# A change to a kernel

A Trainium2 kernel in raw Bass. Each change is traced through the code before it is run; then its result is given, and at the end why.

## The inputs

From the reference program:

~~~python
kernel_name = 'mk_prb_d1_jaxref_r4_63e233'
~~~

The reference program's inputs, by name, type and shape:

~~~text
L0_attn_hidden_states: float32 [8, 1024, 256]
L0_attn_Wq: float32 [256, 256]
L0_attn_Wk: float32 [256, 256]
L0_attn_Wv: float32 [256, 256]
L0_attn_Wo: float32 [256, 256]
L0_ffn_wqkv: float32 [2, 256, 1536]
L0_ffn_q_scale: float32 [2, 64]
L0_ffn_k_scale: float32 [2, 64]
L0_ffn_wo: float32 [2, 512, 256]
L0_ffn_ln_g: float32 [2, 256]
L0_ffn_ln_b: float32 [2, 256]
L0_ffn_w1: float32 [2, 256, 1364]
L0_ffn_b1: float32 [2, 1364]
L0_ffn_w2: float32 [2, 682, 256]
L0_ffn_b2: float32 [2, 256]
~~~

## The kernel

This version passes the check below. Parts that the changes do not touch are left out, as marked.

~~~python
# ... lines 1 to 4 stand in the diff
F32 = mybir.dt.float32
BF16 = mybir.dt.bfloat16
ALU = mybir.AluOpType
ACT = mybir.ActivationFunctionType
AX = mybir.AxisListType.X
P = 128
DIM = 256
KC = DIM // P
TILES = 8
SEQ = P * TILES
# ... lines 15 to 20 stand in the diff
SW = SLOTS * TD
PAST = TILES // 2
FORMS = P + VP
# ... lines 24 to 27 left out
LAYERS, HEADS, HD = 2, 8, 64
INNER = HEADS * HD
# ... lines 30 to 36 left out
ENDS = GATE_ROW + FLAST
UPW = 2 * FULL + ENDS
# ... lines 39 to 47 stand in the diff
            return ctx.enter_context(nc.semaphore("t_" + name))
        ps = ctx.enter_context(nc.psum_tensor("t_ps", [P, 8, 512], F32))
# ... lines 50 to 60 stand in the diff
        own_s = sb("own_s", [P, P + 1])
        zero_s = sb("zero_s", [P, 1])
        krows = sb("krows", [P, GROUPS, PAST, GH, TD])
        ksum = sb("ksum", [P, PAST * GH])
        xs = early_s[:, 0:TILES * DIM].rearrange("p (t d) -> p t d", d=DIM)
        xn = sb("xn", [P, TILES, DIM])
# ... lines 67 to 77 left out
        rest_w = space[:, PAST * GH * FORMS:PAST * GH * FORMS + 512]
# ... lines 79 to 81 left out
        state_rest = small[:, FORMS + P:FORMS + 2 * P]
        rest = sb("rest", [P, 2, 512])
# ... lines 84 to 100 stand in the diff
        rstd_ready = sem("rstd_ready")
        xn_ready = sem("xn_ready")
# ... lines 103 to 127 left out
        before_ready = sem("before_ready")
        score_ps = sem("score_ps")
# ... lines 130 to 146 stand in the diff
        CONST_IN = 16 * len(consts)
# ... lines 148 to 155 stand in the diff
        NU = len(UNITS)
        SQUARES = NU - 1
# ... lines 158 to 173 left out
        def _(sp):
            def load(b):
                sp.dma_start(xs[:, :, :], x[b].rearrange("(t p) d -> p t d", p=P)).then_inc(x_in, 16)
            def read_den(b, g):
                sp.wait_ge(yT_ready, 2 * (b * GROUPS + g) + 2)
                sp.dma_start(den_flat[:, :], yT[ONE[g % 2]:P:VP, g, :]).then_inc(den_in, 16)
            def write_den(b, g):
                sp.wait_ge(den_inverse, b * GROUPS + g + 1)
                if g >= 1:
                    sp.wait_ge(y_group, b * (GROUPS - 1) + g)
                elif b >= 1:
                    sp.wait_ge(y_ready, b * TILES)
                sp.dma_start(den[ONE[g % 2]:P:VP, :], den_flat[:, :]).then_inc(den_out, 16)
            def store_xn(b):
                sp.wait_ge(xn_ready, b * TILES + TILES)
                sp.dma_start(xn_d[b].rearrange("(t p) d -> p t d", p=P), xn[:, :, :]).then_inc(xn_stored, 16)
            def store_xnT(b):
                sp.wait_ge(xnT_ready, b * TILES + TILES)
# ... lines 192 to 198 stand in the diff
                    for i in range(2):
                        sp.wait_ge(qkT_in[i], 16 * 2 * SLOTS * (2 * b))
                sp.wait_ge(low, b * BLOCKS + m + 1)
                sp.dma_start(parts_d[a, :, row:row + P, col:col + 512].rearrange("s r n -> r s n"), parts[:, m % PARTS, :, :])\
# ... lines 203 to 212 left out
            def heads(b):
                if b == 0:
                    sp.wait_ge(ones_set, 6 + 2 * TH)
# ... lines 216 to 228 left out
            for b in range(B):
                for g in range(GROUPS - 1):
                    if g + 2 < GROUPS:
                        load_heads(b, g + 2)
                    if b == B - 1 and g == GROUPS - 2:
                        sp.wait_ge(xn_ready, B * TILES)
                        sp.wait_ge(xnT_stored, 16 * B)
                        sp.wait_ge(xn_stored, 16 * B)
                        sp.wait_ge(stored, 16 * (B - 1))
                        for dst, src, landed in first:
# ... lines 239 to 253 stand in the diff
            sp.wait_ge(stored, 16 * (B - 1))
            sp.wait_ge(xnT_stored, 16 * B)
        @block.gpsimd
        def _(pool):
# ... lines 258 to 262 left out
            g.memset(den[:, :], 1.0).then_inc(ones_set, 1)
            g.memset(bsum[:, :, :], 0.0).then_inc(ones_set, 1)
            pool.wait_ge(ones_set, 5)
            for h in range(TH):
                one = ONE[h // GH % 2]
                g.memset(vals[:, :, h, one:one + 1], 1.0).then_inc(ones_set, 1)
                g.memset(bsum[:, h, one:one + 1], float(P)).then_inc(ones_set, 1)
# ... lines 270 to 277 left out
            def normalise(b, n):
                pool.wait_ge(spread, SPREADS * b + 2 * n + 2)
                for c in range(0, SEQ, PIECE):
                    last = g.tensor_tensor(yT[:, n, c:c + PIECE], yT[:, n, c:c + PIECE], den[:, c:c + PIECE], ALU.mult)
                last.then_inc(y_group, 1)
            def add_pair(b):
                pool.wait_ge(y_group, b * (GROUPS - 1) + 2)
                for c in range(0, SEQ, PIECE):
                    last = g.tensor_tensor(yT[:, 1, c:c + PIECE], yT[:, 0, c:c + PIECE], yT[:, 1, c:c + PIECE], ALU.add)
                last.then_inc(y_pair, 1)
            def pairs(b, group):
# ... lines 289 to 301 left out
                g.tensor_tensor(psi[:, :, o:o + TD // 2], k[:, :, 0:TD:2], k[:, :, 1:TD:2], ALU.mult).then_inc(pairs_ready, 1)
            def attention(b):
                pairs(b, 0)
                pairs(b, 1)
                if b + 1 < B:
                    root(b + 1)
                pairs(b, 2)
# ... lines 309 to 316 stand in the diff
                attention(b)
                if b + 1 < B:
                    split(b + 1)
        @block.vector
        def _(dve):
# ... lines 322 to 333 left out
            def layer_norm(b, t):
# ... lines 335 to 338 left out
                v.scalar_tensor_tensor(xn[:, t, :], xs[:, t, :], mv[:, t, 0:1], rstd[:, t:t + 1].to_broadcast([P, DIM]),
                                       ALU.subtract, ALU.mult).then_inc(xn_ready, 1)
            def invert_den(b, g):
                dve.wait_ge(den_in, 16 * (b * GROUPS + g + 1))
                v.reciprocal(den_flat[:, :], den_flat[:, :]).then_inc(den_inverse, 1)
            def spread_den(b, g):
                dve.wait_ge(den_out, 16 * (b * GROUPS + g + 1))
                v.stream_shuffle(den[:, :], den[:, :], [ONE[g % 2]] * 32).then_inc(spread, 1)
            def keep_den(b, g):
                dve.wait_ge(spread, SPREADS * b + 2 * g + 1)
                v.tensor_scalar_mul(den[:, :], den[:, :], keep_s[:, g % 2:g % 2 + 1]).then_inc(spread, 1)
            def normalise(b, t):
                g, cols = GROUPS - 1, slice(t * P, (t + 1) * P)
                i, odd = b * TILES + t, g % 2
                if t == 0:
                    dve.wait_ge(y_group, b * (GROUPS - 1) + g)
                    dve.wait_ge(spread, SPREADS * (b + 1))
                v.scalar_tensor_tensor(yT[:, g, cols], yT[:, g, cols], keep_s[:, odd:odd + 1], den[:, cols], ALU.mult, ALU.mult)\
                    .then_inc(y_tile, 1)
                dve.wait_ge(y_tile, i + 1)
                v.tensor_tensor(yT[:, g, cols], yT[:, g - 1, cols], yT[:, g, cols], ALU.add).then_inc(y_ready, 1)
# ... lines 360 to 387 left out
            def attention(b, following):
# ... lines 389 to 415 left out
                def other_rows(g):
# ... lines 417 to 431 left out
                    v.tensor_scalar(psi[:, :, ROW_ONE:FORMS], ksum[:, :].unsqueeze(2).to_broadcast([P, PAST * GH, FORMS - ROW_ONE]),
                                    -1.0 / (FORMS - ROW_ONE), 3.0 / (FORMS - ROW_ONE), ALU.mult, ALU.add).then_inc(ksum_ready, 1)
                    dve.wait_ge(ksum_ready, 4 * group + 4)
                    v.tensor_tensor(squares, squares, k, ALU.mult).then_inc(psi_rest, 1)
                for g in range(GROUPS):
# ... lines 437 to 465 left out
                    if g >= 1:
                        invert_den(b, g - 1)
                add_before(GROUPS - 1, 1)
# ... lines 469 to 476 stand in the diff
                for t in range(2 * quarter, 2 * quarter + 2):
                    for l in range(LAYERS):
                        v.tensor_tensor(rot[:, t, l].rearrange("p a b d -> p (a b d)"), rot[:, t, l].rearrange("p a b d -> p (a b d)"),
                                        qks_s[:, l].rearrange("p a b d -> p (a b d)"), ALU.mult)
# ... lines 481 to 487 left out
            for b in range(B - 1):
# ... lines 489 to 498 stand in the diff
            act.wait_ge(const_in, CONST_IN)
            a.activation(forms_s[:, :], rest[0:SW, 0, 0:FORMS], ACT.Copy).then_inc(forms_set, 1)
            act.wait_ge(forms_set, 1)
            act.wait_ge(ones_set, 5 + 2 * TH)
            def copy_xT(b, t):
# ... lines 504 to 506 left out
                a.activation(xnT[:, :, 1 + t * P:1 + (t + 1) * P], ps[:, 2 + t % 2, 0:KC * P].rearrange("p (c n) -> p c n", c=KC),
                             ACT.Copy).then_inc(xnT_ready, 1)
            def copy_v(b, t):
                act.wait_ge(v_ps, b * TILES + t + 1)
                if t < PAST:
                    a.activation(krows[:, :, t, :, :], ps[:, 6 + t % 2, TH * TD:2 * TH * TD].rearrange("p (g h d) -> p g h d", h=GH, d=TD),
                                 ACT.Copy).then_inc(krows_ready, 1)
# ... lines 514 to 517 left out
            def copy_out(b, t):
                if t == 0 and b >= 1:
                    act.wait_ge(stored, 16 * b)
                act.wait_ge(ao_ps, b * TILES + t + 1)
                a.activation(ao[:, t, :], ps[:, t % 2, 0:DIM], ACT.Copy).then_inc(ao_ready, 1)
            def copy_high(b, m):
# ... lines 524 to 530 left out
                a.activation(parts[:, m % PARTS, 0, :], ps[:, block_bank(m), :], ACT.Copy).then_inc(high, 1)
            def copy_mid(b, m):
                act.wait_ge(rest_ready, b * BLOCKS + m + 1)
                a.activation(parts[:, m % PARTS, 1, :], rest[:, m % 2, :], ACT.Copy).then_inc(mid, 1)
# ... lines 535 to 583 left out
            def attention(b):
                first = b * GROUPS * AS
                for n in range(GROUPS * NU):
# ... lines 587 to 591 left out
                    if kind == "rest":
                        if n // NU == 0:
                            act.wait_ge(parts_out[1], 16 * (BLOCKS // 2) * (b + 1))
                        if first + s >= AS:
                            act.wait_ge(pv_done, first + s - AS + 1)
# ... lines 597 to 599 left out
                    else:
                        if pair == 0 and first + s >= RING:
                            act.wait_ge(pv_done, first + s - RING + 1)
# ... lines 603 to 608 left out
            for b in range(B - 1):
# ... lines 610 to 617 stand in the diff
            pe.wait_ge(const_in, CONST_IN)
# ... lines 619 to 644 left out
            def out_project(b, t):
                if t == 0:
                    pe.wait_ge(y_pair, b + 1)
                pe.wait_ge(y_ready, b * TILES + t + 1)
                if t >= 2:
                    pe.wait_ge(ao_ready, b * TILES + t - 1)
                for n in range(GROUPS // 2):
                    last = mm(ps[:, t % 2, 0:DIM], yT[:, 2 * n + 1, t * P:(t + 1) * P], wo_s[:, n, :], start=(n == 0), stop=(n == GROUPS // 2 - 1))
                last.then_inc(ao_ps, 1)
# ... lines 654 to 685 left out
            def attention(b):
# ... lines 687 to 743 left out
                def attend(g, i):
# ... lines 745 to 747 left out
                    if i < 2 and g >= 1:
                        pe.wait_ge(yT_ready, 2 * (group - 1) + i + 1)
# ... lines 750 to 783 left out
            for b in range(B - 1):
# ... lines 785 to 792 stand in the diff
        u[f, i] = u[f, j] = 1.0
    for i in range(TD):
        u[ROW_SQUARES + i, i] = u[ROW_LINEAR + i, i] = 1.0
    forms = np.zeros((SLOTS, TD, FORMS), np.float32)
    for part in range(3):
        forms[Q_SLOTS.index(part)] = u.T
# ... lines 799 to 802 left out
    return forms.reshape(SW, FORMS), own
def taylor_constants():
# ... lines 805 to 807 left out
    earlier = 16.0 * ((t[:, None] < t[None, :]) & (t[:, None] // PAST == t[None, :] // PAST))
# ... lines 809 to 815 stand in the diff
        def sem(name):
            return ctx.enter_context(nc.semaphore("f_" + name))
# ... lines 818 to 821 left out
        ps = ctx.enter_context(nc.psum_tensor("f_ps", [P, 8, 512], F32))
# ... lines 823 to 828 stand in the diff
        w2_s = sb("w2_s", [P, LAYERS, FB, DIM])
        ln_s = sb("ln_s", [P, LAYERS, 2, KC])
        mhalf = sb("f_mhalf", [P, 2 * HEADS])
        def per_thread(name, shape):
            return [[sb(f"{name}{s}{l}", shape) for l in range(LAYERS)] for s in range(2)]
# ... lines 834 to 841 stand in the diff
        yout = per_stream("yout", [P, DIM])
        xb = per_stream("xb", [P, DIM])
        qk = sb("qk", [P, 2 * HEADS, HD])
        sq = sb("sq", [P, 2 * HEADS, HD])
        cosine = sb("cosine", [P, 2 * HEADS, HD])
        turned = sb("turned", [P, 2 * HEADS, HD])
# ... lines 848 to 926 left out
        x2_ready = sem("x2_ready")
# ... lines 928 to 933 stand in the diff
        ROUNDS = PAIRS * TILES
        SLOTS = 4 * ROUNDS
        block = ctx.enter_context(nc.Block())
# ... lines 937 to 970 left out
        def _(sp):
            def rows_of(s, it):
                return slice(it * P + s * PAIRS * SEQ, it * P + s * PAIRS * SEQ + P)
            def load_xn(s, it):
                sp.dma_start(xin[s][:, :], xn_rows[rows_of(s, it), :]).then_inc(xn_in[s], 16)
            def load_hT(s, it):
                t = it % TILES * P
                rows = xnT_d[s * PAIRS + it // TILES]
                sp.dma_start(hT[s][0][:, 0:P], rows[1, :, t:t + P]).then_inc(hT_in[s], 16)
# ... lines 980 to 986 stand in the diff
                n, s, l, it = step
                sp.wait_ge(x1_ready, n + 1)
                sp.dma_start(xsh[s][l][1:113, :], x1[s][l][0:112, P:DIM]).then_inc(shifted[s][l], 16)
                sp.dma_start(xsh[s][l][113:P, :], x1[s][l][112:P - 1, P:DIM]).then_inc(shifted[s][l], 16)
            def keep_k(step):
                n, s, l, it = step
                sp.wait_ge(score_ps, 4 * n + 4)
                sp.dma_start(kT[s][l][:, :, 0:P], kT[s][l][:, :, P:2 * P]).then_inc(k_kept[s][l], 16)
            def keep_v(step):
                n, s, l, it = step
                sp.wait_ge(oT_ps, n + 1)
                sp.dma_start(vw[s][l][0:HALF, MIDDLE, :], vw[s][l][HALF:P, OWN, :]).then_inc(v_kept[s][l], 16)
                sp.dma_start(vw[s][l][0:HALF, OLDEST, :], vw[s][l][0:HALF, OWN, :]).then_inc(v_kept[s][l], 16)
                sp.dma_start(vw[s][l][HALF:P, OLDEST, :], vw[s][l][0:HALF, OWN, :]).then_inc(v_kept[s][l], 16)
            def place_v(step):
                n, s, l, it = step
                sp.wait_ge(v_ready, n + 1)
                sp.dma_start(vw[s][l][HALF:P, MIDDLE, :], vw[s][l][0:HALF, OWN, :]).then_inc(v_placed[s][l], 16)
                sp.dma_start(vw[s][l][0:HALF, NEWEST, :], vw[s][l][HALF:P, OWN, :]).then_inc(v_placed[s][l], 16)
# ... lines 1006 to 1010 left out
            def store(step):
# ... lines 1012 to 1017 stand in the diff
                    shift(nrm)
# ... lines 1019 to 1031 left out
                    load_hT(cur[1], cur[3] + 1)
                if ffn and ffn[2] == 1:
# ... lines 1034 to 1046 stand in the diff
        def _(pool):
            g = nc.gpsimd
# ... lines 1049 to 1054 left out
            def zero_thread(s, l):
                g.memset(kT[s][l][:, :, 0:P], 0.0).then_inc(zeroed, 1)
                g.memset(vw[s][l][0:HALF, MIDDLE, :], 0.0).then_inc(zeroed, 1)
# ... lines 1058 to 1063 stand in the diff
                g.tensor_tensor(rstd[:, :], ve[:, :], mhalf[:, 0:1], ALU.pow).then_inc(rstd_ready, 1)
            def turn(step, a, ready, rotated, done):
                n, s, l, it = step
                heads = slice(a * HEADS, a * HEADS + HEADS)
# ... lines 1068 to 1070 left out
                for half in range(2):
                    f, z = slice(half * 32, half * 32 + 32), slice(32 - half * 32, 64 - half * 32)
                    sines = rot[:, it % TILES:it % TILES + 1, l, 1, a, f].to_broadcast([P, HEADS, 32])
                    g.tensor_tensor(turned[:, heads, f], qk[:, heads, z], sines, ALU.mult).then_inc(done, 1)
            def norm_k(step):
# ... lines 1076 to 1079 left out
                g.tensor_tensor(rnorm[:, HEADS:], ssq[:, HEADS:], mhalf[:, HEADS:], ALU.pow).then_inc(knorm_ready, 1)
            def norm_q(step):
# ... lines 1082 to 1085 left out
                g.tensor_tensor(rnorm[:, :HEADS], ssq[:, :HEADS], mhalf[:, :HEADS], ALU.pow).then_inc(qnorm_ready, 1)
            def residual(step):
                n, s, l, it = step
                pool.wait_ge(res_in[s], 32 * it + 32)
                g.tensor_tensor(xres[s][:, 0, :], xres[s][:, 0, :], xres[s][:, 1, :], ALU.add).then_inc(xb_ready[s], 1)
                pool.wait_ge(xb_ready[s], 2 * it + 1)
                pool.wait_ge(x1_ready, n + 1)
                g.tensor_tensor(xb[s][:, :], xres[s][:, 0, :], x1[s][l][:, 0:DIM], ALU.add).then_inc(xb_ready[s], 1)
            def slot(nxt, cur, att, nrm, ffn):
                if cur:
                    turn(cur, 1, k_ready, k_rotated, k_turned)
# ... lines 1097 to 1114 stand in the diff
                dve.wait_ge(ready, n + 1)
                table = rot[:, it % TILES:it % TILES + 1, l, 0, a, :].to_broadcast([P, HEADS, HD])
                v.tensor_tensor(cosine[:, heads, :], qk[:, heads, :], table, ALU.mult).then_inc(done, 1)
            def squares(step, a, sq_ready, normed, summed, done):
                n, s, l, it = step
                heads = slice(a * HEADS, a * HEADS + HEADS)
# ... lines 1121 to 1126 left out
            def rotate(step, a, cosd, turned_by, done):
# ... lines 1128 to 1131 left out
                v.tensor_tensor(qk[:, heads, :], cosine[:, heads, :], turned[:, heads, :], ALU.add).then_inc(done, 1)
            def unit_k(step):
# ... lines 1134 to 1136 left out
                v.tensor_tensor(qk[:, HEADS:, :], qk[:, HEADS:, :], rnorm[:, HEADS:].unsqueeze(2).to_broadcast([P, HEADS, HD]),
                                ALU.mult).then_inc(k_unit, 1)
# ... lines 1139 to 1153 left out
            def normalise(step, q):
                n, s, l, it = step
                four = slice(4 * q, 4 * q + 4)
                dve.wait_ge(exped, 4 * n + 2 * q + 2)
                v.reciprocal(rsum[:, four], psum[:, four]).then_inc(rsum_ready, 1)
                dve.wait_ge(rsum_ready, 2 * n + q + 1)
                for h in range(4 * q, 4 * q + 4):
                    last = v.tensor_scalar_mul(chances(h), chances(h), rsum[:, h:h + 1])
                    if h % 2:
                        last.then_inc(prob, 1)
# ... lines 1164 to 1198 left out
            def gated(step):
                n, s, l, it = step
                for j in range(FB):
# ... lines 1202 to 1204 left out
                    v.scalar_tensor_tensor(act_u[0:rows, j, :], ps[0:rows, UP[j // 2], (j % 2) * 256:(j % 2) * 256 + P],
                                           b1_s[0:rows, l, 0, j:j + 1], act_u[0:rows, j, :], ALU.add, ALU.mult).then_inc(u_ready, 1)
            def add_ffn(step):
                n, s, l, it = step
                if l == 0:
                    dve.wait_ge(down_ps, n + 1)
                    v.tensor_tensor(xmid[s][:, it % 2, :], ps[:, DOWN, 0:DIM], x1[s][l][:, 0:DIM], ALU.add).then_inc(x2_ready, 1)
                else:
# ... lines 1213 to 1216 left out
                    v.tensor_tensor(yout[s][:, :], ps[:, DOWN, 0:DIM], xb[s][:, :], ALU.add).then_inc(x2_ready, 1)
            def slot(nxt, cur, att, nrm, ffn):
                if nrm:
                    add_attention(nrm)
                if att:
                    normalise(att, 0)
                if cur:
                    cosines(cur, 1, k_ready, k_cosd)
                if att:
# ... lines 1226 to 1231 stand in the diff
                    row_statistics(nrm)
                if ffn:
# ... lines 1234 to 1237 left out
                    rotate(cur, 0, q_cosd, q_turned, q_rotated)
                if nrm:
# ... lines 1240 to 1250 stand in the diff
            a = nc.scalar
            act.wait_ge(edges_zero, EDGES)
            def copy_hT(step):
# ... lines 1254 to 1256 left out
                a.activation(hT[s][l][:, 0:1], hT[s][l][:, P:P + 1], ACT.Copy, scale=mask_of(it)[:, 2 * P:2 * P + 1]).then_inc(edge[s][l], 1)
                act.wait_ge(edge[s][l], it + 1)
                act.wait_ge(xT_ps, 2 * it + s + 1)
                a.activation(hT[s][l][:, 1:1 + 2 * P], ps[:, XT, 0:2 * P], ACT.Copy).then_inc(hT_ready, 1)
            def copy_part(step, i, b, part_ps, ready):
                n, s, l, it = step
                act.wait_ge(part_ps, n + 1)
                a.activation(qk[:, i * HEADS:i * HEADS + HEADS, :].rearrange("p h d -> p (h d)"), ps[:, b, :], ACT.Copy).then_inc(ready, 1)
# ... lines 1265 to 1271 left out
            def copy_v(step):
# ... lines 1273 to 1276 left out
                a.activation(vw[s][l][:, OWN, :], ps[:, V, :], ACT.Copy).then_inc(v_ready, 1)
            def copy_kT(step):
# ... lines 1279 to 1282 left out
                a.activation(kT[s][l][:, :, P:2 * P], ps[:, KT, :].rearrange("p (c n) -> p c n", n=P), ACT.Copy).then_inc(kT_ready, 1)
            def copy_qT(step):
                n, s, l, it = step
                act.wait_ge(qT_ps, n + 1)
                a.activation(qT[:, :, :], ps[:, QT, :].rearrange("p (c n) -> p c n", n=P), ACT.Copy).then_inc(qT_ready, 1)
# ... lines 1288 to 1294 left out
            def copy_pT(step):
                n, s, l, it = step
                for i in range(3):
                    act.wait_ge(pT_ps, 3 * n + i + 1)
                    a.activation(pT[:, 4 * i:4 * i + 4, :].rearrange("p a n -> p (a n)"), ps[:, i, :], ACT.Copy).then_inc(pT_ready, 1)
            def copy_oT(step):
                n, s, l, it = step
                act.wait_ge(oT_ps, n + 1)
                a.activation(oT[:, :, :].rearrange("p (z y) n -> p y z n", y=2),
                             ps[:, OT:OT + 2, 0:2 * P].rearrange("p y (z n) -> p y z n", n=P), ACT.Copy).then_inc(oT_ready, 1)
            def gelus(step):
# ... lines 1306 to 1308 left out
                for j in range(FB):
# ... lines 1310 to 1314 left out
                    else:
                        last = a.activation(act_u[0:FLAST, j, :], ps[GATE_ROW:GATE_ROW + FLAST, UP[j // 2], 256:256 + P], ACT.Gelu,
# ... lines 1317 to 1322 stand in the diff
                        exps(att, p)
                if cur:
                    copy_part(cur, 1, K, k_ps, k_ready)
                if att:
                    exps(att, 3)
                if cur:
# ... lines 1329 to 1340 stand in the diff
                    a.activation(primed_s[:, :], mhalf[:, 0:1], ACT.Exp)
                if att:
# ... lines 1343 to 1347 left out
        def _(pe):
            mm, tr = nc.tensor.matmul, nc.tensor.transpose
            def x_T(step):
# ... lines 1351 to 1355 left out
                tr(ps[:, XT, P:2 * P], xmid[s][:, it % 2, 0:P], id_s[:, :]).then_inc(xT_ps, 1)
            def project(step, i, b, done):
                n, s, l, it = step
                if l == 0:
                    pe.wait_ge(hT_in[s], 32 * it + 32)
# ... lines 1361 to 1403 left out
            def prob_T(step):
                n, s, l, it = step
                pe.wait_ge(masked, 4 * n + 4)
                for h in range(HEADS):
                    if h % 2 == 0:
                        pe.wait_ge(prob, 4 * n + h // 2 + 1)
                    last = tr(ps[:, h // 4, (h % 4) * P:(h % 4 + 1) * P], pr[:, h // 4 * 2 + h % 2, h // 2 % 2 * 2 * P:h // 2 % 2 * 2 * P + P], id_s[:, :])
                    if h % 4 == 3:
                        last.then_inc(pT_ps, 1)
                for p in range(HEADS // 2):
                    last = tr(ps[:, 2, p * P:(p + 1) * P], pr[:, p, P:2 * P], id_s[:, :])
# ... lines 1415 to 1420 stand in the diff
                    return slice(h % 2 * HD, h % 2 * HD + HD), OT + h // 2 % 2, h // 4 * P
                for h in range(HEADS):
# ... lines 1423 to 1439 left out
            def out_project(step):
                n, s, l, it = step
                if n == 0:
                    pe.wait_ge(wo_in, 16)
                pe.wait_ge(oT_ready, n + 1)
                for c in range(INNER // P):
                    last = mm(ps[:, WO, 0:DIM], oT[:, c, :], wo_s[:, l, c, :], start=(c == 0), stop=(c == INNER // P - 1))
                last.then_inc(wo_ps, 1)
# ... lines 1448 to 1453 left out
            def up(step, cur, nrm):
# ... lines 1455 to 1470 left out
                for c in range(KC):
                    last = mm(ps[0:ENDS, UP[2], 256:256 + P], w1_s[:, l, c, 2 * FULL:UPW], hnT[:, c, :], start=(c == 0), stop=(c == KC - 1))
                last.then_inc(up_ps, 1)
            def down(step):
                n, s, l, it = step
                for j in range(FB):
# ... lines 1477 to 1488 stand in the diff
                    pe.wait_ge(q_ready, cur[0] + 1)
# ... lines 1490 to 1495 stand in the diff
                    pe.wait_ge(k_unit, cur[0] + 1)
# ... lines 1497 to 1534 left out
def program(nc, B, d, xn_d, attn_d, parts_d, xnT_d, out):
    with ExitStack() as ctx:
# ... lines 1537 to 1547 stand in the diff
        hT_0 = [early_s[:, s * EDGE:(s + 1) * EDGE] for s in range(2)]
        xin = [early_s[:, XIN + s * DIM:XIN + (s + 1) * DIM] for s in range(2)]
        xres = [early_s[:, XRES + 2 * s * DIM:XRES + 2 * (s + 1) * DIM].rearrange("p (a d) -> p a d", d=DIM) for s in range(2)]
        first = []
        for s in range(2):
            b = s * (B // 2)
            first += [(hT_0[s][:, 0:P], xnT_d[b][1, :, 0:P], hT_in[s]), (hT_0[s][:, P + 1:EDGE], xnT_d[b][0, :, 1:1 + P], hT_in[s]),
                      (xin[s][:, :], xn_d[b, 0:P, :], xn_in[s]),
                      (xres[s][:, 0, :], d["x"][b, 0:P, :], res_in[s]), (xres[s][:, 1, :], attn_d[b, 0:P, :], res_in[s])]
# ... lines 1557 to 1566 stand in the diff
    import concourse.bacc as _bacc
    from concourse.bass_utils import run_bass_kernel_spmd as _run
    a = {k: np.asarray(v) for k, v in inputs.items()}
    x = a["L0_attn_hidden_states"]
    B = x.shape[0]
# ... lines 1572 to 1611 left out
    xn_d = nc.dram_tensor("xn_dram", x.shape, F32).ap()
    attn_d = nc.dram_tensor("attn_dram", x.shape, F32).ap()
    parts_d = nc.dram_tensor("parts_dram", (2, 3, TH * TD, SEQ), BF16).ap()
    xnT_d = nc.dram_tensor("xnT_dram", (B, KC, P, 1 + SEQ), F32).ap()
    program(nc, B, d, xn_d, attn_d, parts_d, xnT_d, out)
    return _run(nc, [arrays], core_ids=[0]).results[0]["out_dram"]
~~~

## The check

Each version is built for the chip and then run in the instruction-level simulator with its race detector on. The run must end, and the outputs must be finite and agree with the reference within bounds. A version can fail by a data race, a semaphore race, a deadlock, NaN or inf, wrong values, a read of memory that it has not written, or a refusal by the build. The simulator fills memory that was never written with NaN and refuses most reads of bytes that still belong to an earlier tile.

## Change 1, to the kernel above

~~~diff
--- before.py
+++ after.py
@@ -1,4 +1,5 @@
 from contextlib import ExitStack
+from dataclasses import dataclass
 import numpy as np
 import concourse.bass as bass
 from concourse import mybir
@@ -15,6 +16,8 @@
 TH, TD = 16, 16
 GROUPS, GH = 4, 4
 VP = 32
+PIECE = SEQ // 4
+SPREADS = 2 * (GROUPS - 1) + 1
 VALUES = (slice(0, TD), slice(TD, VP))
 ONE = (TD, 0)
 SLOTS = 6
@@ -39,9 +42,34 @@
 LN_EPS = 1e-5
 Q_SLOTS, K_SLOTS = (0, 0, 0, 1, 1, 2), (0, 1, 2, 0, 1, 0)
 STEPS = [[(0, 0, 0)], [(4, 1, 0)], [(1, 0, P), (3, 0, 0)], [(2, 0, 2 * P), (6, 1, 0)], [(5, 1, P), (7, 1, 0)]]
+@dataclass
+class Tail:
+    yT: object
+    den: object
+    den_flat: object
+    keep_s: object
+    wo_s: object
+    ao: object
+    stored: object
+    last_stored: object
+    yT_ready: object
+    den_in: object
+    den_inverse: object
+    den_out: object
+    spread: object
+    y_group: object
+    y_pair: object
+    y_tile: object
+    y_ready: object
+    ao_ps: object
+    ao_ready: object
 def taylor_block(nc, B, x, wqk, wv, wo, ident, causal, earlier, eps_rows, keep_rows, forms, own_head, later, xn_d, attn_d, parts_d, xnT_d,
-                 id_s, ao, rot, qks_s, early_s, first, last_stored):
+                 id_s, rot, qks_s, early_s, first, bsum, tail):
     with ExitStack() as ctx:
+        yT, den, den_flat, keep_s, wo_s, ao = tail.yT, tail.den, tail.den_flat, tail.keep_s, tail.wo_s, tail.ao
+        stored, yT_ready, den_in, den_inverse, den_out = tail.stored, tail.yT_ready, tail.den_in, tail.den_inverse, tail.den_out
+        spread, y_group, y_pair, y_tile, y_ready = tail.spread, tail.y_group, tail.y_pair, tail.y_tile, tail.y_ready
+        ao_ps, ao_ready = tail.ao_ps, tail.ao_ready
         def sb(name, shape, dt=F32):
             return ctx.enter_context(nc.sbuf_tensor(name, shape, dt))
         def sem(name):
@@ -50,11 +78,9 @@
         RING = 3
         wqk_s = sb("wqk_s", [P, KC, 512])
         wv_s = sb("wv_s", [P, KC, TH * TD])
-        wo_s = sb("two_s", [P, GROUPS // 2, DIM])
         causal_s = sb("causal_s", [P, 2 * P])
         earlier_s = sb("earlier_s", [TILES, TILES])
         eps_s = sb("eps_s", [P, 2])
-        keep_s = sb("keep_s", [P, 2])
         four_s = sb("four_s", [P, 1])
         mhalf = sb("mhalf", [P, TILES])
         forms_s = sb("forms_s", [SW, FORMS], BF16)
@@ -84,17 +110,12 @@
         vals = sb("vals", [P, TILES, TH, VP])
         qkT = [sb(f"qkT{i}", [SW, 2, GH, SEQ], BF16) for i in range(2)]
         weights = sb("weights", [P, RING * GH, 512])
-        bsum = sb("bsum", [TILES, TH, VP])
         before = sb("before", [P, GROUPS, TILES])
-        yT = sb("yT", [P, GROUPS, SEQ])
-        den = sb("den", [P, SEQ])
-        den_flat = sb("den_flat", [P, GH * SEQ // P])
         const_in = sem("const_in")
         later_in = sem("later_in")
         ones_set = sem("ones_set")
         forms_set = sem("forms_set")
         x_in = sem("x_in")
-        stored = sem("stored")
         xn_stored = sem("xn_stored")
         stats = sem("stats")
         var_ready = sem("var_ready")
@@ -130,17 +151,6 @@
         squared = sem("squared")
         diag = sem("diag")
         pv_done = sem("pv_done")
-        yT_ready = sem("yT_ready")
-        den_in = sem("den_in")
-        den_inverse = sem("den_inverse")
-        den_out = sem("den_out")
-        spread = sem("spread")
-        y_group = sem("y_group")
-        y_pair = sem("y_pair")
-        y_tile = sem("y_tile")
-        y_ready = sem("y_ready")
-        ao_ps = sem("ao_ps")
-        ao_ready = sem("ao_ready")
         consts = [(wqk_s[:, :, :], wqk), (wv_s[:, :, :], wv), (wo_s[:, :, :], wo), (id_s[:, :], ident),
                   (causal_s[:, :], causal), (earlier_s[:, :], earlier), (eps_s[:, :], eps_rows), (keep_s[:, :], keep_rows),
                   (rest[0:SW, 0, 0:FORMS], forms), (own_s[:, :], own_head)]
@@ -148,8 +158,6 @@
         NS = len(STEPS)
         AS = NS + 1
         BLOCKS = 8
-        PIECE = SEQ // 4
-        SPREADS = 2 * (GROUPS - 1) + 1
         UNITS = [(kind, i, pair) for kind, i, pair in
                  [("near", i, pair) for i in range(NS) for pair in range(2)] + [("state", NS, 0)] +
                  [("past", NS, pair) for pair in range(2)] + [("rest", NS, 0)]]
@@ -192,7 +200,7 @@
                 sp.dma_start(xnT_d[b].rearrange("c p t -> p c t"), xnT[:, :, :]).then_inc(xnT_stored, 16)
             def store_attn(b):
                 sp.wait_ge(ao_ready, b * TILES + TILES)
-                sp.dma_start(attn_d[b].rearrange("(t p) d -> p t d", p=P), ao[:, :, :]).then_inc(stored if b + 1 < B else last_stored, 16)
+                sp.dma_start(attn_d[b].rearrange("(t p) d -> p t d", p=P), ao[:, :, :]).then_inc(stored, 16)
             def store_parts(b, m):
                 a, row, col = block_rows(m)
                 if b >= 1 and m in (0, BLOCKS // 2):
@@ -239,15 +247,14 @@
                             sp.dma_start(dst, src).then_inc(landed, 16)
                     read_den(b, g)
                     write_den(b, g)
-                read_den(b, GROUPS - 1)
                 if b + 1 < B:
+                    read_den(b, GROUPS - 1)
                     store_xn(b + 1)
-                if b + 2 < B:
-                    load(b + 2)
-                write_den(b, GROUPS - 1)
-                if b + 1 < B:
+                    if b + 2 < B:
+                        load(b + 2)
+                    write_den(b, GROUPS - 1)
                     heads(b + 1)
-                store_attn(b)
+                    store_attn(b)
                 if b < len(later):
                     sp.dma_start(*later[b]).then_inc(later_in, 16)
             sp.wait_ge(xn_stored, 16 * B)
@@ -309,8 +316,9 @@
                 normalise(b, 0)
                 pairs(b, 3)
                 normalise(b, 1)
-                normalise(b, 2)
-                add_pair(b)
+                if b + 1 < B:
+                    normalise(b, 2)
+                    add_pair(b)
             root(0)
             split(0)
             for b in range(B):
@@ -469,8 +477,9 @@
                 if following is not None:
                     for t in range(TILES // 2, TILES):
                         layer_norm(following, t)
-                spread_den(b, GROUPS - 2)
-                keep_den(b, GROUPS - 2)
+                if b + 1 < B:
+                    spread_den(b, GROUPS - 2)
+                    keep_den(b, GROUPS - 2)
             def scale_tables(quarter):
                 if quarter == 0:
                     dve.wait_ge(later_in, 16 * len(later))
@@ -489,10 +498,6 @@
                 attention(b, b + 1)
                 project(b + 1, b)
             attention(B - 1, None)
-            invert_den(B - 1, GROUPS - 1)
-            spread_den(B - 1, GROUPS - 1)
-            for t in range(TILES):
-                normalise(B - 1, t)
         @block.scalar
         def _(act):
             a = nc.scalar
@@ -610,8 +615,6 @@
                 attention(b)
                 project(b + 1, b)
             attention(B - 1)
-            for t in range(TILES):
-                copy_out(B - 1, t)
         @block.tensor
         def _(pe):
             mm, tr = nc.tensor.matmul, nc.tensor.transpose
@@ -785,8 +788,6 @@
                 attention(b)
                 project(b + 1, b)
             attention(B - 1)
-            for t in range(TILES):
-                out_project(B - 1, t)
 def past_forms():
     u = np.zeros((FORMS, TD), np.float32)
     for f, (i, j) in enumerate(PAIRS_IJ):
@@ -809,7 +810,7 @@
     one = np.stack([k % VP == row for row in ONE], 1)
     return np.tile(causal, (1, 2)), earlier.astype(np.float32), np.where(one, TEPS, 0.0).astype(np.float32), np.where(one, 0.0, 1.0).astype(np.float32)
 def transformer_block(nc, PAIRS, x, xn_d, attn_d, xnT_d, wqkv_s, wo, w1, b1, w2, ln, id_s, rot, masks_s, hT_0, xin, xres,
-                      hT_in, xn_in, res_in, last_stored, out):
+                      hT_in, xn_in, res_in, kT_1, vw_1, tail, out):
     with ExitStack() as ctx:
         def sb(name, shape, dt=F32):
             return ctx.enter_context(nc.sbuf_tensor(name, shape, dt))
@@ -823,6 +824,7 @@
         SCORES = (0, 1, 2, 3)
         XT, HNT, K, V, Q, KT, QT, OT, WO, DOWN = 4, 5, 4, 5, 5, 4, 5, 6, 7, 3
         UP = (6, 7, 4)
+        TAIL = (6, 7)
         wo_s = sb("fwo_s", [P, LAYERS, INNER // P, DIM])
         w1_s = sb("w1_s", [P, LAYERS, KC, UPW])
         b1_s = sb("b1_s", [P, LAYERS, 2, FB])
@@ -834,8 +836,8 @@
         def per_stream(name, shape):
             return [sb(f"{name}{s}", shape) for s in range(2)]
         hT = [[hT_0[s], sb(f"hT{s}1", [P, 1 + 2 * P])] for s in range(2)]
-        kT = per_thread("kT", [P, HEADS // 2, 2 * P])
-        vw = per_thread("vw", [P, 4, INNER])
+        kT = [[sb(f"kT{s}0", [P, HEADS // 2, 2 * P]), kT_1[s]] for s in range(2)]
+        vw = [[sb(f"vw{s}0", [P, 4, INNER]), vw_1[s]] for s in range(2)]
         x1 = per_thread("x1", [P, DIM + P])
         xsh = per_thread("xsh", [P, P])
         xmid = per_stream("xmid", [P, 2, DIM])
@@ -928,6 +930,8 @@
         REST_IN = 16 * 3
         EDGES, ZEROED = 1 + 2, 5
         THREADS = [(s, l) for l in range(LAYERS) for s in range(2)]
+        yT, den, den_flat = tail.yT, tail.den, tail.den_flat
+        BATCH, LAST = 2 * PAIRS - 1, GROUPS - 1
         STREAMS = range(2)
         PAIRS_OF_HEADS = [(0, 2), (1, 3), (4, 6), (5, 7)]
         MIDDLE, OWN, OLDEST, NEWEST = range(4)
@@ -980,7 +984,7 @@
                 sp.dma_start(hT[s][0][:, P + 1:2 * P + 1], rows[0, :, t + 1:t + 1 + P]).then_inc(hT_in[s], 16)
             def load_residual(s, it):
                 if s == 1 and it == ROUNDS - TILES:
-                    sp.wait_ge(last_stored, 16)
+                    sp.wait_ge(tail.last_stored, 16)
                 sp.dma_start(xres[s][:, 0, :], x_rows[rows_of(s, it), :]).then_inc(res_in[s], 16)
                 sp.dma_start(xres[s][:, 1, :], attn_rows[rows_of(s, it), :]).then_inc(res_in[s], 16)
             def shift(step):
@@ -1012,6 +1016,16 @@
                 n, s, l, it = step
                 sp.wait_ge(x2_ready, n + 1)
                 sp.dma_start(out_rows[rows_of(s, it), :], yout[s][:, :]).then_inc(y_out[s], 16)
+            def read_last_den():
+                sp.wait_ge(tail.yT_ready, 2 * (BATCH + 1) * GROUPS)
+                sp.dma_start(den_flat[:, :], yT[ONE[LAST % 2]:P:VP, LAST, :]).then_inc(tail.den_in, 16)
+            def write_last_den():
+                sp.wait_ge(tail.den_inverse, (BATCH + 1) * GROUPS)
+                sp.wait_ge(tail.y_group, (BATCH + 1) * (GROUPS - 1))
+                sp.dma_start(den[ONE[LAST % 2]:P:VP, :], den_flat[:, :]).then_inc(tail.den_out, 16)
+            def store_last_attn():
+                sp.wait_ge(tail.ao_ready, (BATCH + 1) * TILES)
+                sp.dma_start(attn_d[BATCH].rearrange("(t p) d -> p t d", p=P), tail.ao[:, :, :]).then_inc(tail.last_stored, 16)
             def slot(nxt, cur, att, nrm, ffn):
                 if nrm:
                     n, s, l, it = nrm
@@ -1034,13 +1048,17 @@
                     store(ffn)
                 if att and not last_tile(att[3]):
                     keep_v(att)
+            read_last_den()
             sp.dma_start(wo_s[:, :, :, :], wo).then_inc(wo_in, 16)
             sp.dma_start(ln_s[:, :, :, :], ln).then_inc(ln_in, 16)
             sp.dma_start(b1_s[:, :, :, :], b1).then_inc(rest_in, 16)
+            write_last_den()
             sp.dma_start(w1_s[:, :, :, :], w1).then_inc(rest_in, 16)
             sp.dma_start(w2_s[:, :, :, :], w2).then_inc(rest_in, 16)
             for j in range(-1, SLOTS + 3):
                 slot(*steps_at(j))
+                if j == 2:
+                    store_last_attn()
             for s in STREAMS:
                 sp.wait_ge(y_out[s], 16 * ROUNDS)
         @block.gpsimd
@@ -1058,6 +1076,15 @@
                 g.memset(vw[s][l][:, OLDEST, :], 0.0).then_inc(zeroed, 1)
                 g.memset(x1[s][l][:, DIM:], 0.0).then_inc(zeroed, 1)
                 g.memset(xsh[s][l][0:1, :], 0.0).then_inc(zeroed, 1)
+            def normalise_last_pair():
+                pool.wait_ge(tail.spread, SPREADS * BATCH + 2 * (GROUPS - 1))
+                for c in range(0, SEQ, PIECE):
+                    last = g.tensor_tensor(yT[:, LAST - 1, c:c + PIECE], yT[:, LAST - 1, c:c + PIECE], den[:, c:c + PIECE], ALU.mult)
+                last.then_inc(tail.y_group, 1)
+            def add_pair():
+                for c in range(0, SEQ, PIECE):
+                    last = g.tensor_tensor(yT[:, 1, c:c + PIECE], yT[:, 0, c:c + PIECE], yT[:, 1, c:c + PIECE], ALU.add)
+                last.then_inc(tail.y_pair, 1)
             def ln_root(step):
                 n, s, l, it = step
                 pool.wait_ge(var_ready, n + 1)
@@ -1097,18 +1124,43 @@
                     turn(cur, 0, q_ready, q_rotated, q_turned)
                     norm_k(cur)
                     norm_q(cur)
-                    if 1 <= cur[0] + 1 < len(THREADS):
-                        zero_thread(*THREADS[cur[0] + 1])
+                    if cur[0] == 0:
+                        add_pair()
+                        zero_thread(*THREADS[1])
+                    if cur[0] in (2, 3):
+                        pool.wait_ge(tail.ao_ps, (BATCH + 1) * TILES)
+                        zero_thread(*THREADS[cur[0]])
                 if nrm:
                     ln_root(nrm)
                 if nrm and nrm[2] == 1:
                     residual(nrm)
             zero_thread(*THREADS[0])
             g.memset(act_u[:, FB - 1, :], 1.0).then_inc(zeroed, 1)
+            normalise_last_pair()
             run(pool, slot)
         @block.vector
         def _(dve):
             v = nc.vector
+            def spread_den_of_pair():
+                dve.wait_ge(tail.den_out, 16 * (BATCH * GROUPS + LAST))
+                v.stream_shuffle(den[:, :], den[:, :], [ONE[(LAST - 1) % 2]] * 32).then_inc(tail.spread, 1)
+                dve.wait_ge(tail.spread, SPREADS * BATCH + 2 * LAST - 1)
+                v.tensor_scalar_mul(den[:, :], den[:, :], tail.keep_s[:, (LAST - 1) % 2:(LAST - 1) % 2 + 1]).then_inc(tail.spread, 1)
+            def invert_last_den():
+                dve.wait_ge(tail.den_in, 16 * (BATCH + 1) * GROUPS)
+                v.reciprocal(den_flat[:, :], den_flat[:, :]).then_inc(tail.den_inverse, 1)
+            def spread_last_den():
+                dve.wait_ge(tail.den_out, 16 * (BATCH + 1) * GROUPS)
+                v.stream_shuffle(den[:, :], den[:, :], [ONE[LAST % 2]] * 32).then_inc(tail.spread, 1)
+            def normalise_last(t):
+                i, cols = BATCH * TILES + t, slice(t * P, (t + 1) * P)
+                if t == 0:
+                    dve.wait_ge(tail.spread, SPREADS * (BATCH + 1))
+                    dve.wait_ge(tail.y_group, (BATCH + 1) * (GROUPS - 1))
+                v.scalar_tensor_tensor(yT[:, LAST, cols], yT[:, LAST, cols], tail.keep_s[:, LAST % 2:LAST % 2 + 1], den[:, cols],
+                                       ALU.mult, ALU.mult).then_inc(tail.y_tile, 1)
+                dve.wait_ge(tail.y_tile, i + 1)
+                v.tensor_tensor(yT[:, LAST, cols], yT[:, LAST - 1, cols], yT[:, LAST, cols], ALU.add).then_inc(tail.y_ready, 1)
             def cosines(step, a, ready, done):
                 n, s, l, it = step
                 heads = slice(a * HEADS, a * HEADS + HEADS)
@@ -1226,6 +1278,8 @@
                     normalise(att, 1)
                 if cur:
                     squares(cur, 1, sqk_ready, knorm_ready, ssqk_sum, ssqk_ready)
+                    if cur[0] == 0:
+                        spread_last_den()
                     cosines(cur, 0, q_ready, q_cosd)
                     squares(cur, 0, sqq_ready, qnorm_ready, ssqq_sum, ssqq_ready)
                 if nrm:
@@ -1240,11 +1294,16 @@
                     layer_norm(nrm)
                 if ffn:
                     add_ffn(ffn)
+                if cur and cur[0] == 0:
+                    for t in range(TILES):
+                        normalise_last(t)
                 if cur:
                     for p in range(4):
                         mask_scores(cur, p)
                 if nrm:
                     copy_hnT(nrm)
+            spread_den_of_pair()
+            invert_last_den()
             run(dve, slot)
         @block.scalar
         def _(act):
@@ -1317,6 +1376,11 @@
                                             bias=b1_s[GATE_ROW:GATE_ROW + FLAST, l, 1, j:j + 1])
                     if j % 2:
                         last.then_inc(gate_ready, 1)
+            def copy_last_out(t):
+                if t == 0:
+                    act.wait_ge(tail.stored, 16 * BATCH)
+                act.wait_ge(tail.ao_ps, BATCH * TILES + t + 1)
+                a.activation(tail.ao[:, t, :], ps[:, TAIL[t % 4 // 2], t % 2 * DIM:t % 2 * DIM + DIM], ACT.Copy).then_inc(tail.ao_ready, 1)
             def slot(nxt, cur, att, nrm, ffn):
                 if att:
                     for p in range(3):
@@ -1329,12 +1393,18 @@
                     square(cur, 1, k_ready, ssqk_sum, sqk_ready)
                     copy_part(cur, 0, Q, q_ps, q_ready)
                     square(cur, 0, q_ready, ssqq_sum, sqq_ready)
+                if cur and cur[0] == 1:
+                    for t in range(TILES // 2):
+                        copy_last_out(t)
                 if ffn:
                     gelus(ffn)
                 if cur:
                     copy_v(cur)
                 if att:
                     copy_pT(att)
+                if cur and cur[0] == 1:
+                    for t in range(TILES // 2, TILES):
+                        copy_last_out(t)
                 if cur:
                     copy_kT(cur)
                     copy_qT(cur)
@@ -1415,6 +1485,8 @@
                 last.then_inc(pT_ps, 1)
             def attend(step):
                 n, s, l, it = step
+                if n == 0:
+                    pe.wait_ge(tail.ao_ready, (BATCH + 1) * TILES)
                 pe.wait_ge(v_ready, n + 1)
                 pe.wait_ge(v_placed[s][l], 32 * it + 32)
                 def place_of(h):
@@ -1477,12 +1549,25 @@
                     pe.wait_ge(u_ready, n * FB + max(j + 1, 2))
                     last = mm(ps[:, DOWN, 0:DIM], act_u[:, j, :], w2_s[:, l, j, :], start=(j == 0), stop=(j == FB - 1))
                 last.then_inc(down_ps, 1)
+            def project_last(t):
+                if t == 0:
+                    pe.wait_ge(tail.y_pair, BATCH + 1)
+                pe.wait_ge(tail.y_ready, BATCH * TILES + t + 1)
+                if t >= 4:
+                    pe.wait_ge(tail.ao_ready, BATCH * TILES + t - 3)
+                for n in range(GROUPS // 2):
+                    last = mm(ps[:, TAIL[t % 4 // 2], t % 2 * DIM:t % 2 * DIM + DIM], yT[:, 2 * n + 1, t * P:(t + 1) * P], tail.wo_s[:, n, :],
+                              start=(n == 0), stop=(n == GROUPS // 2 - 1))
+                last.then_inc(tail.ao_ps, 1)
             def slot(nxt, cur, att, nrm, ffn):
                 if cur:
                     project(cur, 1, K, k_ps)
                     if ffn:
                         pe.wait_ge(hnT_ready, ffn[0] + 1)
                     project(cur, 0, Q, q_ps)
+                if cur and cur[0] == 1:
+                    for t in range(TILES // 2):
+                        project_last(t)
                 if ffn:
                     up(ffn, cur, nrm)
                 if cur:
@@ -1490,6 +1575,9 @@
                     project(cur, 2, V, v_ps)
                 if att:
                     prob_T(att)
+                if cur and cur[0] == 1:
+                    for t in range(TILES // 2, TILES):
+                        project_last(t)
                 if ffn:
                     down(ffn)
                 if cur:
@@ -1537,11 +1625,26 @@
         wqkv_s = ctx.enter_context(nc.sbuf_tensor("wqkv_s", [P, LAYERS, KC, 3 * INNER], F32))
         id_s = ctx.enter_context(nc.sbuf_tensor("id_s", [P, P], F32))
         ao = ctx.enter_context(nc.sbuf_tensor("ao", [P, TILES, DIM], F32))
+        late_s = ctx.enter_context(nc.sbuf_tensor("late_s", [P, 2, 6 * INNER], F32))
+        den_flat = ctx.enter_context(nc.sbuf_tensor("den_flat", [P, GH * SEQ // P], F32))
+        keep_s = ctx.enter_context(nc.sbuf_tensor("keep_s", [P, 2], F32))
         rot = ctx.enter_context(nc.sbuf_tensor("rot", [P, TILES, LAYERS, 2, 2, HD], F32))
         qks_s = ctx.enter_context(nc.sbuf_tensor("qks_s", [P, LAYERS, 2, 2, HD], F32))
         masks_s = ctx.enter_context(nc.sbuf_tensor("masks_s", [P, 2, 2 * P + 1], F32))
         early_s = ctx.enter_context(nc.sbuf_tensor("early_s", [P, 2 * (1 + 2 * P) + 6 * DIM], F32))
-        last_stored = ctx.enter_context(nc.semaphore("last_stored"))
+        flat = late_s[:, :, :].rearrange("p a n -> p (a n)")
+        yT = flat[:, 0:GROUPS * SEQ].rearrange("p (g n) -> p g n", n=SEQ)
+        den = flat[:, GROUPS * SEQ:(GROUPS + 1) * SEQ]
+        two_s = flat[:, (GROUPS + 1) * SEQ:(GROUPS + 1) * SEQ + 2 * DIM].rearrange("p (a d) -> p a d", d=DIM)
+        bsum = flat[0:TILES, (GROUPS + 1) * SEQ + 2 * DIM:(GROUPS + 1) * SEQ + 2 * DIM + TH * VP].rearrange("p (h v) -> p h v", v=VP)
+        kT_1 = [late_s[:, s, 0:2 * INNER].rearrange("p (h n) -> p h n", n=2 * P) for s in range(2)]
+        vw_1 = [late_s[:, s, 2 * INNER:6 * INNER].rearrange("p (a n) -> p a n", n=INNER) for s in range(2)]
+        (stored, last_stored, yT_ready, den_in, den_inverse, den_out, spread, y_group, y_pair, y_tile, y_ready, ao_ps, ao_ready) = [
+            ctx.enter_context(nc.semaphore(name)) for name in (
+                "stored", "last_stored", "yT_ready", "den_in", "den_inverse", "den_out", "spread", "y_group", "y_pair", "y_tile", "y_ready",
+                "ao_ps", "ao_ready")]
+        tail = Tail(yT, den, den_flat, keep_s, two_s, ao, stored, last_stored, yT_ready, den_in, den_inverse, den_out, spread, y_group,
+                    y_pair, y_tile, y_ready, ao_ps, ao_ready)
         hT_in, xn_in, res_in = [[ctx.enter_context(nc.semaphore(f"{name}{s}")) for s in range(2)] for name in ("hT_in", "xn_in", "res_in")]
         EDGE = 1 + 2 * P
         XIN, XRES = 2 * EDGE, 2 * EDGE + 2 * DIM
@@ -1557,10 +1660,10 @@
         later = [(wqkv_s[:, :, :, :], d["wqkv"]), (rot[:, :, 0, :, :, :], d["rotary"]), (rot[:, :, 1, :, :, :], d["rotary"]),
                  (qks_s[:, :, :, :, :], d["scales"].partition_broadcast(P)), (masks_s[:, :, :], d["masks"])]
         taylor_block(nc, B, d["x"], d["t_wqk"], d["t_wv"], d["t_wo"], d["ident"], d["causal"], d["earlier"],
-                     d["eps_rows"], d["keep_rows"], d["forms"], d["own_head"], later, xn_d, attn_d, parts_d, xnT_d, id_s, ao, rot, qks_s, early_s,
-                     first, last_stored)
+                     d["eps_rows"], d["keep_rows"], d["forms"], d["own_head"], later, xn_d, attn_d, parts_d, xnT_d, id_s, rot, qks_s, early_s,
+                     first, bsum, tail)
         transformer_block(nc, B // 2, d["x"], xn_d, attn_d, xnT_d, wqkv_s, d["wo"], d["w1"], d["b1"], d["w2"], d["ln"], id_s, rot, masks_s,
-                          hT_0, xin, xres, hT_in, xn_in, res_in, last_stored, out)
+                          hT_0, xin, xres, hT_in, xn_in, res_in, kT_1, vw_1, tail, out)
 def chunked(w):
     return w.reshape(-1, P, w.shape[-1]).transpose(1, 0, 2)
 def kernel(**inputs):
~~~

### Trace

1. The diff, hunk by hunk.
- `dataclass` is imported; `PIECE` and `SPREADS` (7) move to module level.
- `Tail` carries `yT`, `den`, `den_flat`, `keep_s`, `wo_s`, `ao` and 13 semaphores across both blocks; the local allocations go.
- Block 1, SP: `store_attn` always increments `stored`; for b = B-1 `read_den(b,3)`, `write_den(b,3)` and `store_attn` are dropped.
- Block 1, Pool: `normalise(B-1,2)` and `add_pair(B-1)` are dropped. DVE: `spread_den`/`keep_den(B-1,2)`, `invert_den`, `spread_den(B-1,3)` and `normalise` are dropped. ACT and PE: `copy_out`/`out_project(B-1,t)` are dropped.
- Block 2: `TAIL = (6, 7)`; `kT[s][1]`, `vw[s][1]` become views of `late_s`; `BATCH = B-1`, `LAST = 3`.
- Block 2 gains `read_last_den`, `write_last_den`, `store_last_attn` (SP), `normalise_last_pair`, `add_pair`, a moved `zero_thread` (Pool), four den and normalise functions (DVE), `copy_last_out` (ACT), `project_last` and a wait in `attend` (PE).
- `program`: `late_s` [128, 2, 3072] holds `yT`, `den`, `two_s`, `bsum`, and later `kT_1`, `vw_1`.

2. Layout of `late_s`, in fp32 columns of `flat` (6144 in all). `yT` 0:4096, `den` 4096:5120, `two_s` 5120:5632, `bsum` 5632:6144 (16·32 = 512). They fit exactly and do not overlap. `kT_1[0]` 0:1024, `vw_1[0]` 1024:3072, `kT_1[1]` 3072:4096, `vw_1[1]` 4096:6144. Block 1 trades its own 24 KiB for `late_s`; block 2 drops 2·(4+8) KiB of layer-1 `kT`/`vw`. Growth is a few dozen bytes, so no sum is needed.

3. Semaphore counts, b = BATCH. `spread` gains 7 per batch; block 1 leaves it at 7b+4. `spread_den_of_pair` waits `den_out` ≥ 16(4b+3), met by `write_den(b,2)` in the loop `range(GROUPS - 1)`. The shuffle gives 7b+5, the wait asks 7b+2·3−1 = 7b+5, the multiply gives 7b+6, which is Pool's wait 7b+2·3. `y_group` goes from 3b+2 to 3b+3. `spread_last_den` gives 7b+7, as `normalise_last(0)` asks. `stored` is incremented B−1 times and `copy_last_out(0)` waits 16·BATCH. All of these agree.

4. `den_flat` and `den`. Can `read_last_den` overwrite `den_flat` while `write_den(b,2)` still reads it? It waits only on `yT_ready`, and no printed SP wait on `den_out` stands between. They now lie in different blocks; the Trainium skill does not say what a block end drains. `yT_ready` for group 3 and DVE's order around lines 437 to 465 are left out, so this stays open. `write_last_den` waits `den_inverse` ≥ 4b+4 and `y_group` ≥ 3b+3, so `normalise_last_pair` has finished reading `den`, and that followed the shuffle and multiply through `spread`.

5. Pool `add_pair` has no wait on `y_group`, where block 1's version waited for 3b+2. Groups 0 and 1 were normalised in block 1, and `write_den(b,2)` waited `y_group` ≥ 3b+2. From there the chain is `den_out`, DVE shuffle, `spread` ≥ 7b+6 waited by Pool in `normalise_last_pair`, which precedes `add_pair`. The read of `yT[:, 0]` and `yT[:, 1]` is ordered by that chain.

6. Aliased zeroing. `THREADS` = (0,0), (1,0), (0,1), (1,1). `zero_thread(0,1)` writes parts of 0:3072 and `zero_thread(1,1)` parts of 3072:6144, each after `ao_ps` ≥ 8(b+1). The last `project_last` has then read `yT[:, 1]`, `yT[:, 3]` and `two_s`, and its waits on `y_pair` and `y_ready` cover the readers of `yT[:, 0]`, `yT[:, 2]` and `den`. The `zeroed` increments keep their order: thread 0, `act_u`, threads 1, 2, 3. The zeroing now sits in slot n instead of n−1. `copy_v` of a layer-1 step writes `OWN` and `copy_kT` the upper half, both on ACT after `copy_last_out(7)`, which waited the same `ao_ps`. The waits on `zeroed` are left out.

7. Deadlock? In the slot with cur[0] = 0: SP `write_last_den` needs `invert_last_den` and `normalise_last_pair`, both issued before `run`. DVE `spread_last_den` needs only that DMA; `normalise_last` has no wait on PE. In the slot with cur[0] = 1, `project_last` needs `y_pair` and `y_ready` from the previous slot. `project_last(4)` waits `ao_ready` ≥ 8b+1; ACT reaches `copy_last_out(0)` after `copy_part` and `square` of step 1, and the producers of `copy_part` come earlier on PE. ACT's `copy_pT(0)` needs `prob_T`, issued before `project_last(4)`. `attend(0)` waits for all eight copies, which stand before ACT's `copy_kT`. No cycle shows in the printed lines.

8. PSUM places of the tail. `TAIL[t % 4 // 2]`, columns `t % 2 * DIM`: t=0 bank 6, 0:256; t=1 bank 6, 256:512; t=2 bank 7, 0:256; t=3 bank 7, 256:512; t=4 bank 6, 0:256; t=5 bank 6, 256:512; t=6 and 7 bank 7. All use 128 partitions, hence all four quadrants. Accumulation is sound: each group's two matmuls finish before the next `start=True` in the bank, and that clears bits, not data. Byte reuse is closed: t ≥ 4 waits `ao_ready` ≥ 8b+t−3, the copy of t−4.

9. Can ACT read a bank while PE writes it? `copy_last_out(0)` waits `ao_ps` ≥ 8b+1, set by the last matmul of t=0, and reads bank 6, 0:256. `project_last(1)` waits only `y_ready` ≥ 8b+2, since `if t >= 4` is false, and `y_ready` was filled in the previous slot. It writes bank 6, 256:512, directly after t=0, at the moment the copy of t=0 is released. Nothing orders the two. The Trainium skill, page "PSUM — Partial Sum Buffer", states that two engines on one bank and quadrant collide even at disjoint columns, and that PSUM is to be guarded by bank, not address. The same gap holds for copy 2 against t=3 in bank 7. `project_last(4)` waits only copy 0 and writes bank 6 while copy 1 may read it; likewise t=5 against copy 4, t=6 against copy 3, t=7 against copy 6. The removed `out_project` alternated banks `t % 2` and waited `ao_ready` for t−2, so it never shared a bank. This is an unordered PE write and ACT read of one bank.

10. Remaining places. Banks 6 and 7 are also `OT`, `WO` and `UP`; `attend(0)` waits all eight copies, and `out_project` and `up` follow it on PE. `store_last_attn` at j == 2 waits `ao_ready` ≥ 8(b+1), and `load_residual` waits `last_stored`. The new DVE operands start at partition 0 in SBUF, and Pool touches no PSUM.

11. Weighing. Counts, layout and aliasing close in steps 2, 3, 5 and 6; step 7 shows no cycle; step 4 is open on lines left out. The missing order of step 9 exists on every schedule, first between `copy_last_out(0)` and `project_last(1)` in bank 6. The bytes are disjoint, so a detector that tracks addresses only would let it through; one that tracks banks reports it. The forecast is a data race in the form of a PSUM bank conflict.

Verdict before the run: it fails with a data race (chance of passing: 30 in 100).

### Result

The version failed with a data race.

~~~text
PsumBankConflict: PSUM bank conflict (core 0): Activation READ(f_ps) and the earlier PE WRITE(f_ps) both use PSUM bank 6, partitions 0-31, and nothing orders them: the earlier instruction is PE instruction #7446 and engine Activation is only synchronized with PE instructions through #7444.
Prior Instruction I-36639 :  PE Matmult out=[dt.float32@f_ps_set+3328:[[4096, 128], [1, 256]]] in=[dt.float32@late_s_set+5376:[[6144, 128], [1, 256]], dt.float32@late_s_set+3200:[[6144, 128], [1, 128]]] start_tensor_calc=False stop_tensor_calc=True tile_size=(128, 128) tile_position=(0, 0)  update:S[ao_ps]++1
Current Instruction I-30195 : ACT Activation wait:S[ao_ps]>=57 out=[dt.float32@ao_set:[[2048, 128], [1, 256]]] in=[dt.float32@f_ps_set+3072:[[4096, 128], [1, 256]], 0, 1, 0] func=ActivationFunctionType.Copy  update:S[ao_ready]++1
~~~

## Trying a fix

Step 9 found this fault: PE's out f_ps+3328 is `project_last(1)` in bank 6, columns 256:512, and ACT's in f_ps+3072 is `copy_last_out(0)`, released by `ao_ps` at 57. A repair has to order accesses per bank: alternate banks by tile and await the copy two tiles back.

~~~diff
--- before.py
+++ after.py
@@ -1381,5 +1381,5 @@
                     act.wait_ge(tail.stored, 16 * BATCH)
                 act.wait_ge(tail.ao_ps, BATCH * TILES + t + 1)
-                a.activation(tail.ao[:, t, :], ps[:, TAIL[t % 4 // 2], t % 2 * DIM:t % 2 * DIM + DIM], ACT.Copy).then_inc(tail.ao_ready, 1)
+                a.activation(tail.ao[:, t, :], ps[:, TAIL[t % 2], 0:DIM], ACT.Copy).then_inc(tail.ao_ready, 1)
             def slot(nxt, cur, att, nrm, ffn):
                 if att:
@@ -1554,8 +1554,8 @@
                     pe.wait_ge(tail.y_pair, BATCH + 1)
                 pe.wait_ge(tail.y_ready, BATCH * TILES + t + 1)
-                if t >= 4:
-                    pe.wait_ge(tail.ao_ready, BATCH * TILES + t - 3)
+                if t >= 2:
+                    pe.wait_ge(tail.ao_ready, BATCH * TILES + t - 1)
                 for n in range(GROUPS // 2):
-                    last = mm(ps[:, TAIL[t % 4 // 2], t % 2 * DIM:t % 2 * DIM + DIM], yT[:, 2 * n + 1, t * P:(t + 1) * P], tail.wo_s[:, n, :],
+                    last = mm(ps[:, TAIL[t % 2], 0:DIM], yT[:, 2 * n + 1, t * P:(t + 1) * P], tail.wo_s[:, n, :],
                               start=(n == 0), stop=(n == GROUPS // 2 - 1))
                 last.then_inc(tail.ao_ps, 1)
~~~

Tile t+1 now goes to the other bank, and tile t+2 waits for the copy of tile t, so no matmul meets a copy in one bank. The new risk is a deadlock: `project_last(2)` waits inside the first half for `copy_last_out(0)`, whose printed predecessors on ACT need only earlier PE work. The later zeroing of `kT_1` and `vw_1` rests on left-out waits and may hide a second fault; passing is still likelier. Chance of passing: 80 in 100.

The patched version passed the check.

The pass confirms that one tile per bank, with the wait on the copy two tiles back, orders every projection against the copies, and that the added wait does not deadlock. The patched version was not run on a chip. The patch cures the fault and keeps the tail in the second block. It shortens PE's run-ahead: tiles 2 and 3 wait for copies 0 and 1, where tiles 0 to 3 needed no wait on `ao_ready`. The try's words on the deadlock risk say too much: `copy_last_out(0)` itself also waits for `stored`, and the ACT work before it includes `exps`, whose waits are left out. That no deadlock follows therefore rests on the run, not on the printed lines alone.

## Why change 1 failed

The deciding rule is in the Trainium skill, page "PSUM — Partial Sum Buffer": two engines that access one bank and quadrant at the same time collide, even at disjoint columns. On a chip an overlap raises a collision error and can give the reader wrong data. Block 1's `out_project`, which loses only its calls for the last batch, is protected by alternating banks `t % 2` and waiting for the copy of t−2.

The trace in hindsight. The forecast was right, and step 9 decided it. Two details are off: step 2's growth is 136 bytes per partition in block 2 (`den_flat` 128, `keep_s` 8), more than a few dozen, and step 6's move from slot n−1 to slot n holds for threads 2 and 3 only, since thread 1 is still zeroed in the slot with `cur[0] == 0`. The result settles the doubt in step 11: the detector tracks banks, not only addresses. The other unordered pairs of step 9 are the same fault, and the alternated banks and the waits of the patched version together remove them. Steps 4, 6 and 7 rested partly on left-out lines (`yT_ready` for group 3, the `zeroed` waits, DVE's order). The open `den_flat` question of step 4 is untouched by the patch, and the patched version passes in the simulator, which settles nothing about the chip.

To carry over. When a change packs two matmul outputs into one PSUM bank, list for each evacuating read every PE write to that bank and quadrant, whatever the columns, and find the semaphore or chain of semaphores that orders each pair. Accesses of ACT and DVE to one bank and quadrant need the same ordering.
